# A change to a kernel

A Trainium2 kernel in Tile for eight cores. Each change is traced through the code before it is run; then its result is given, and at the end why.

## The inputs

From the reference program:

~~~python
kernel_name = 'mk_seq_preln_d1_jaxref_r8_9670b2'
~~~

The reference program's inputs, by name, type and shape, before any split over the cores:

~~~text
L0_attn_x: bfloat16 [16, 256, 128]
L0_attn_Wq: bfloat16 [128, 128]
L0_attn_Wk: bfloat16 [128, 128]
L0_attn_Wv: bfloat16 [128, 128]
L0_attn_Wo: bfloat16 [128, 128]
L0_ffn_Wqkv: bfloat16 [6, 128, 3072]
L0_ffn_q_scale: bfloat16 [6, 64]
L0_ffn_k_scale: bfloat16 [6, 64]
L0_ffn_Wo: bfloat16 [6, 1024, 128]
L0_ffn_ln_g: bfloat16 [6, 128]
L0_ffn_ln_b: bfloat16 [6, 128]
L0_ffn_W1: bfloat16 [6, 128, 682]
L0_ffn_b1: bfloat16 [6, 682]
L0_ffn_W2: bfloat16 [6, 341, 128]
L0_ffn_b2: bfloat16 [6, 128]
~~~

## The kernel

This version passes the check below.

~~~python
import contextlib
import math
import ml_dtypes
import numpy as np
from concourse import mybir
from concourse.alu_op_type import AluOpType as Alu
F32 = mybir.dt.float32
BF = mybir.dt.bfloat16
Act = mybir.ActivationFunctionType
AX = mybir.AxisListType
DEPTH = 6
NEG = -1.0e30
def input_shard_spec():
    return {"L0_attn_x": (("core_a", "core_b", "hbm"), None, None)}
def _consts():
    cols = {}
    parts = []
    def add(name, arr):
        a = np.zeros((128, arr.shape[1]), np.float32)
        a[: arr.shape[0]] = arr
        o = sum(p.shape[1] for p in parts)
        cols[name] = (o, arr.shape[1])
        parts.append(a)
    add("ident", np.eye(128))
    add("ones", np.full((128, 128), 1.0 / 128))
    p = np.arange(128)
    E = np.zeros((128, 8, 128))
    Fm = np.zeros((128, 8, 128))
    for c in range(8):
        for half in range(2):
            E[half * 64:(half + 1) * 64, c, 2 * c + half] = 1
            Fm[2 * c + half, c, half * 64:(half + 1) * 64] = 1
    add("E", E.reshape(128, 1024))
    add("F", Fm.reshape(128, 1024))
    e2 = np.zeros((128, 2))
    e2[:64, 0] = 1
    e2[64:, 1] = 1
    add("e2", e2)
    m = np.zeros((128, 2, 4, 2, 32), np.float32)
    a = p % 32
    b = np.arange(32)
    m[:, :, :, 0, :] = np.where(b[None, :] < a[:, None], NEG, 0)[:, None, None]
    m[:, :, :, 1, :] = np.where(b[None, :] > a[:, None], NEG, 0)[:, None, None]
    m[:32, 0, :, 0, :] = NEG
    add("lmask", m.reshape(128, 512))
    tri = np.where(p[None, :] > p[:, None], NEG, 0)
    add("tri", tri)
    return np.concatenate(parts, 1).astype(ml_dtypes.bfloat16), cols
def _rope():
    half = np.arange(0, 64, 2, dtype=np.float64)
    inv = 1.0 / 10000.0 ** (half / 64)
    t = np.arange(256, dtype=np.float64)
    fr = t[:, None] * inv[None, :]
    base = (half + 0.4 * 64) / (1.4 * 64)
    power = (t - 128) / 16
    sc = base[None, :] ** power[:, None]
    cos, sin = np.cos(fr), np.sin(fr)
    out = np.zeros((128, 4, 256), np.float32)
    for which in range(2):
        s = sc if which == 0 else 1.0 / sc
        C = np.concatenate([cos * s, cos * s], 1).T
        S = np.concatenate([-sin * s, sin * s], 1).T
        out[:64, 2 * which] = C
        out[64:, 2 * which] = C
        out[:64, 2 * which + 1] = S
        out[64:, 2 * which + 1] = S
    return out.reshape(128, 1024)
def kernel(tc, ins, outs):
    with contextlib.ExitStack() as es:
        _Kernel(tc, ins, outs, es).run()
CH = [(0, 128), (128, 256), (341, 469), (469, 597), (256, 341), (597, 682)]
LNS = 65536.0
class _Kernel:
    def __init__(self, tc, ins, outs, es):
        self.tc, self.nc, self.ins, self.out = tc, tc.nc, ins, outs[0]
        self.cst = es.enter_context(tc.sbuf_pool(name="cst", bufs=1))
        self.wp = es.enter_context(tc.sbuf_pool(name="wp", bufs=3))
        self.wk = es.enter_context(tc.sbuf_pool(name="wk", bufs=2))
        self.ps = es.enter_context(tc.psum_pool(name="ps", bufs=3))
        self.W = {}
    def bank(self, tag, name, dt=F32):
        bufs = {"u": 3, "s": 3, "o": 2}[tag]
        return self.ps.tile([128, 512 if dt == F32 else 1024], dt, name=name, tag="ps_" + tag, bufs=bufs)
    def C(self, name, rows=128):
        o, n = self.cc[name]
        return self.cb[:rows, o:o + n]
    def pc(self, i, l):
        return self.pcol[:, i, l:l + 1]
    def setup(self):
        nc, ins, cst = self.nc, self.ins, self.cst
        cb_np, self.cc = _consts()
        cdram = nc.inline_tensor(cb_np, name="cbf")
        rdram = nc.inline_tensor(_rope(), name="rope")
        nc.scalar.preload_act_table_set("natural_log_exp_and_others")
        self.xrow = cst.tile([128, 2, 2, 128], BF, name="xrow")
        self.cb = cst.tile([128, cb_np.shape[1]], BF, name="cb")
        self.w0 = cst.tile([128, 4, 128], BF, name="w0")
        nc.sync.dma_start(self.xrow[:, 0], ins["L0_attn_x"][0, :, :].rearrange("(p i) d -> p i d", i=2))
        nc.scalar.dma_start(self.cb[:, 0:256], cdram[:, 0:256])
        for i, n in enumerate(["Wq", "Wk", "Wv", "Wo"]):
            (nc.sync if i % 2 else nc.scalar).dma_start(self.w0[:, i, :], ins["L0_attn_" + n][:, :])
        nc.sync.dma_start(self.xrow[:, 1], ins["L0_attn_x"][1, :, :].rearrange("(p i) d -> p i d", i=2))
        nc.sync.dma_start(self.cb[:, 256:], cdram[:, 256:])
        NR = 128 * 4 + 128 + 128 + 682 + 128
        prow = cst.tile([6, NR], BF, name="prow")
        off = 0
        poff = {}
        for key, src in (("qs", "L0_ffn_q_scale"), ("ks", "L0_ffn_k_scale")):
            poff[key] = off
            for r in range(2):
                nc.gpsimd.dma_start(prow[:, off + 64 * r:off + 64 * r + 64], ins[src][:, :])
            off += 128
            poff[key + "s"] = off
            for r in range(2):
                nc.gpsimd.dma_start(prow[:, off + 64 * r:off + 64 * r + 32], ins[src][:, 32:64])
                nc.gpsimd.dma_start(prow[:, off + 64 * r + 32:off + 64 * r + 64], ins[src][:, 0:32])
            off += 128
        for key, src, n in (("g", "L0_ffn_ln_g", 128), ("b", "L0_ffn_ln_b", 128), ("b1", "L0_ffn_b1", 682),
                            ("b2", "L0_ffn_b2", 128)):
            poff[key] = off
            nc.gpsimd.dma_start(prow[:, off:off + n], ins[src][:, :])
            off += n
        self.prow, self.poff = prow, poff
        self.rope = cst.tile([128, 4, 256], F32, name="rope")
        self.load_layer(0)
        nc.sync.dma_start(self.rope[:], rdram[:, :].rearrange("p (a b) -> p a b", a=4))
        self.load_layer(1)
        self.load_layer(2)
        self.epsb = cst.tile([128, 1], F32, name="epsb")
        nc.vector.memset(self.epsb[:], 1e-5)
        self.kb = cst.tile([128, 2], F32, name="kb")
        nc.vector.memset(self.kb[:, 0:1], 0.5 * math.log(LNS))
        nc.vector.memset(self.kb[:, 1:2], 0.5 * math.log(LNS) + math.log(8.0))
        self.xs = {}
        for b in range(2):
            for k in range(2):
                t = cst.tile([128, 256], BF, name="xs%d%d" % (b, k))
                nc.vector.memset(t[64:128, 0:1], 0.0)
                self.xs[b, k] = t
        self.rk = []
        for b in range(2):
            t = cst.tile([128, 256], BF, name="rk%d" % b)
            nc.vector.memset(t[:], 0.0)
            self.rk.append(t)
        self.x1 = [cst.tile([128, 256], F32, name="x1_%d" % b) for b in range(2)]
        self.sres = [cst.tile([128, 256], F32, name="sres%d" % b) for b in range(2)]
        self.mine = cst.tile([128, 2, 256], BF, name="mine")
        self.every = cst.tile([128, 8, 512], BF, name="every")
        self.w0T = cst.tile([128, 4, 128], BF, name="w0T")
        self.w0p = cst.tile([128, 2, 16, 32], BF, name="w0p")
        nc.vector.memset(self.w0p[:], 0.0)
    def params(self):
        nc = self.nc
        pst = self.bank("s", "pst")
        self.pcol = self.cst.tile([128, 13, 6], F32, name="pcol")
        self.lnb = self.cst.tile([128, 6], BF, name="lnb")
        specs = [("qs", 0, 128), ("qss", 0, 128), ("ks", 0, 128), ("kss", 0, 128), ("g", 0, 128), ("b", 0, 128),
                 ("b2", 0, 128)] + [("b1", a, b) for a, b in CH]
        for i, (k, a, b) in enumerate(specs):
            nc.tensor.matmul(pst[:b - a, i * 6:i * 6 + 6], self.prow[:, self.poff[k] + a:self.poff[k] + b],
                             self.ident[:6, :6], start=True, stop=True)
        nc.vector.tensor_copy(self.pcol[:, 0:11, :], pst[:, 0:66].rearrange("p (a b) -> p a b", b=6))
        nc.vector.tensor_copy(self.pcol[:85, 11:13, :], pst[:85, 66:78].rearrange("p (a b) -> p a b", b=6))
        nc.vector.tensor_copy(self.lnb[:], self.pcol[:, 5, :])
    def load_layer(self, l):
        if l >= DEPTH:
            return
        nc, wp, ins = self.nc, self.wp, self.ins
        w = {}
        w["qkv"] = wp.tile([128, 3072], BF, name="qkv")
        nc.sync.dma_start(w["qkv"][:], ins["L0_ffn_Wqkv"][l, :, :])
        w["o"] = wp.tile([128, 8, 128], BF, name="wo")
        src = ins["L0_ffn_Wo"][l, :, :].rearrange("(g j d) n -> j d g n", g=4, j=4)
        for j in range(4):
            half, k = j // 2, j % 2
            nc.sync.dma_start(w["o"][half * 64:half * 64 + 64, k * 4:k * 4 + 4, :], src[j])
        w["1"] = wp.tile([128, 682], BF, name="w1")
        nc.sync.dma_start(w["1"][:], ins["L0_ffn_W1"][l, :, :])
        w["2"] = wp.tile([128, 3, 128], BF, name="w2")
        nc.sync.dma_start(w["2"][:, 0:2, :], ins["L0_ffn_W2"][l, 0:256, :].rearrange("(c p) n -> p c n", p=128))
        nc.sync.dma_start(w["2"][:85, 2, :], ins["L0_ffn_W2"][l, 256:341, :])
        self.W[l] = w
    def prep_layer(self, l, eng):
        if l >= DEPTH:
            return
        nc, wp, w = self.nc, self.wp, self.W[l]
        w["qkB"] = wp.tile([128, 32, 64], BF, name="qkB", bufs=2)
        qk = w["qkv"][:, 0:2048].rearrange("p (h two d) -> p h two d", two=2, d=32)
        eng.tensor_copy(w["qkB"][:, :, 0:32], qk[:, :, 1, :])
        eng.tensor_copy(w["qkB"][:, :, 32:64], qk[:, :, 0, :])
        w["tab"] = wp.tile([128, 4, 256], BF, name="tab", bufs=2)
        for i in (2, 3, 0, 1):
            eng.tensor_scalar(w["tab"][:, i, :], self.rope[:, i, :], self.pc(i, l), None, Alu.mult)
        w["1g"] = wp.tile([128, 682], BF, name="w1g", bufs=2)
        eng.tensor_scalar(w["1g"][:], w["1"][:], self.pc(4, l), None, Alu.mult)
        pb = self.bank("s", "pb")
        for i, (a, b) in enumerate(CH):
            nc.tensor.matmul(pb[:b - a, i:i + 1], w["1"][:, a:b], self.lnb[:, l:l + 1], start=True, stop=True)
        w["bias"] = wp.tile([128, 6], F32, name="bias")
        nc.vector.tensor_tensor(w["bias"][:, 0:4], pb[:, 0:4], self.pcol[:, 7:11, l], Alu.add)
        nc.vector.tensor_tensor(w["bias"][:85, 4:6], pb[:85, 4:6], self.pcol[:85, 11:13, l], Alu.add)
    def layernorm(self, b, src_b, src_sub, out_dt):
        nc, wk = self.nc, self.wk
        pm = self.bank("s", "pm")
        nc.tensor.matmul(pm[:, 0:256], self.ones, src_b, start=True, stop=True)
        xc = wk.tile([128, 256], out_dt, name="xc%s%d" % ("f" if out_dt == F32 else "b", b))
        nc.vector.tensor_tensor(xc[:], src_sub, pm[:, 0:256], Alu.subtract)
        sq = wk.tile([128, 256], BF, name="lnsq%d" % b)
        nc.vector.tensor_tensor(sq[:], xc[:], xc[:], Alu.mult)
        nc.tensor.matmul(pm[:, 256:512], self.ones, sq[:], start=True, stop=True)
        ve = wk.tile([128, 256], F32, name="ve%d" % b)
        nc.scalar.activation(ve[:], pm[:, 256:512], Act.Ln, bias=self.epsb[:])
        rs = wk.tile([128, 256], out_dt, name="rs%s%d" % ("f" if out_dt == F32 else "b", b))
        nc.scalar.activation(rs[:], ve[:], Act.Exp, scale=-0.5)
        return xc, rs
    def shift(self, b, k):
        nc, xs, s = self.nc, self.xs[b, k], self.sres[b]
        nc.vector.tensor_copy(xs[0:64, :], s[0:64, :])
        nc.vector.tensor_copy(xs[64:128, 1:256], s[64:128, 0:255])
        return xs
    def w0_prep(self):
        nc = self.nc
        pw = self.bank("s", "pw", BF)
        for i in range(4):
            nc.tensor.transpose(pw[:, i * 128:(i + 1) * 128], self.w0[:, i, :], self.ident)
        nc.vector.tensor_copy(self.w0T[:], pw[:, 0:512].rearrange("p (a b) -> p a b", a=4))
        nc.vector.tensor_copy(self.w0p[:, :, :, 0:8], self.w0T[:, 0:2, :].rearrange("p a (h d) -> p a h d", d=8))
    def first(self, b):
        nc, wk, ident = self.nc, self.wk, self.ident
        pxt = self.bank("s", "pxt", BF)
        for i in range(2):
            nc.tensor.transpose(pxt[:, i * 128:(i + 1) * 128], self.xrow[:, b, i, :], ident)
        x0 = wk.tile([128, 256], F32, name="x0_%d" % b, bufs=1)
        xb0 = wk.tile([128, 256], BF, name="xb0_%d" % b, bufs=1)
        pv_ = pxt[:, 0:256].rearrange("p (i q) -> p q i", i=2)
        nc.vector.tensor_copy(xb0[:].rearrange("p (q i) -> p q i", i=2), pv_)
        nc.scalar.copy(x0[:].rearrange("p (q i) -> p q i", i=2), pv_)
        yield 1.0
        xc, rs = self.layernorm(b, xb0[:], x0[:], BF)
        xn = wk.tile([128, 256], BF, name="xn0_%d" % b, bufs=1)
        nc.vector.tensor_tensor(xn[:], xc[:], rs[:], Alu.mult)
        yield 1.5
        if b == 0:
            self.w0_prep()
        qkT = wk.tile([128, 2, 4, 256], BF, name="qkT%d" % b, bufs=1, tag="kt%d" % b)
        for g2 in range(2):
            for which in range(2):
                pq = self.bank("u", "pq")
                for k in range(2):
                    g = g2 * 2 + k
                    nc.tensor.matmul(pq[:, k * 256:(k + 1) * 256],
                                     self.w0p[:, which, 4 * g:4 * g + 4, :].rearrange("p a b -> p (a b)"), xn[:],
                                     start=True, stop=True)
                dst = qkT[:, which, 2 * g2:2 * g2 + 2, :].rearrange("p a b -> p (a b)")
                if which == 0:
                    nc.scalar.activation(dst, pq[:], Act.Copy, scale=1.0 / math.sqrt(8.0))
                else:
                    nc.vector.tensor_copy(dst, pq[:])
            yield 1.0
        v9 = wk.tile([128, 2, 16, 9], BF, name="v9_%d" % b, bufs=1)
        nc.gpsimd.memset(v9[:], 1.0)
        pvv = self.bank("u", "pvv")
        for t in range(2):
            nc.tensor.matmul(pvv[:, t * 128:(t + 1) * 128], xn[:, t * 128:(t + 1) * 128], self.w0T[:, 2, :],
                             start=True, stop=True)
        nc.vector.tensor_copy(v9[:, :, :, 0:8], pvv[:, 0:256].rearrange("p (t h d) -> p t h d", t=2, d=8))
        yield 0.5
        po = self.bank("o", "po0")
        nmx = wk.tile([128, 16, 3], F32, name="nmx%d" % b, bufs=1)
        nm1 = wk.tile([128, 16], F32, name="nm1_%d" % b, bufs=1)
        S, P = {}, {}
        def scores(h):
            s = S[h] = self.bank("u", "s0")
            g, j = h // 4, h % 4
            r = slice(32 * j, 32 * j + 8)
            tri2 = self.C("tri").unsqueeze(1).to_broadcast([128, 2, 128])
            nc.tensor.matmul(s[:, 0:512].rearrange("p (a b) -> p a b", b=256)[:, :, 0:128], self.ident, tri2, start=True,
                             stop=False, skip_group_check=True)
            nc.tensor.matmul(s[:, 0:128], qkT[r, 0, g, 0:128], qkT[r, 1, g, 0:128], start=False, stop=False,
                             skip_group_check=True)
            nc.tensor.matmul(s[:, 128:384], qkT[r, 0, g, 128:256], qkT[r, 1, g, 0:256], start=False, stop=True,
                             skip_group_check=True)
            nc.vector.tensor_reduce(nmx[:, h, :], s[:, 0:384].rearrange("p (a b) -> p a b", a=3), AX.X, Alu.max,
                                    negate=True)
            nc.vector.tensor_tensor(nm1[:, h:h + 1], nmx[:, h, 1:2], nmx[:, h, 2:3], Alu.min)
        def soft(h):
            if h % 2 == 0:
                P[h // 2] = wk.tile([128, 1024], BF, name="P0_%d" % b, tag="P%d" % b)[:, 0:768].rearrange("p (a b) -> p a b", a=2)
            p = P[h // 2]
            s = S.pop(h)
            nc.scalar.activation(p[:, h % 2, 0:128], s[:, 0:128], Act.Exp, bias=nmx[:, h, 0:1])
            nc.scalar.activation(p[:, h % 2, 128:384], s[:, 128:384], Act.Exp, bias=nm1[:, h:h + 1])
        def pv(hp):
            p = P.pop(hp)
            ptp = self.bank("s", "ptp", BF)
            for i in range(6):
                nc.tensor.transpose(ptp[:, i * 128:(i + 1) * 128], p[:, i // 3, (i % 3) * 128:(i % 3 + 1) * 128],
                                    ident)
            pt = wk.tile([128, 1280], BF, name="pt0_%d" % b, tag="PT%d" % b)[:, 0:768].rearrange("p (a b) -> p a b", a=2)
            dst = pt.rearrange("p a b -> p (a b)")
            if hp % 3 == 2:
                nc.scalar.copy(dst, ptp[:, 0:768])
            else:
                nc.vector.tensor_copy(dst, ptp[:, 0:768])
            for k in range(2):
                h = 2 * hp + k
                o0 = po[:, h * 9:h * 9 + 9]
                o1 = po[:, 144 + h * 9:144 + h * 9 + 9]
                nc.tensor.matmul(o0, pt[:, k, 0:128], v9[:, 0, h, :], start=True, stop=True)
                nc.tensor.matmul(o1, pt[:, k, 128:256], v9[:, 0, h, :], start=True, stop=False)
                nc.tensor.matmul(o1, pt[:, k, 256:384], v9[:, 1, h, :], start=False, stop=True)
        for h in range(16 + 4):
            if h < 16:
                scores(h)
            if 2 <= h < 18:
                soft(h - 2)
            if h >= 4 and h % 2 == 0 and h - 4 < 16:
                pv((h - 4) // 2)
            yield 1.0
        aT = wk.tile([128, 256], BF, name="aT%d" % b, bufs=1)
        pat = self.bank("s", "pat", BF)
        rd = wk.tile([128, 2, 16], F32, name="rd0_%d" % b, bufs=1)
        pov = po[:, 0:288].rearrange("p (t h d) -> p t h d", t=2, d=9)
        nc.vector.reciprocal(rd[:], pov[:, :, :, 8])
        ar = wk.tile([128, 2, 16, 8], BF, name="ar0_%d" % b, bufs=1)
        for t in range(2):
            nc.vector.tensor_tensor(ar[:, t], pov[:, t, :, 0:8], rd[:, t].unsqueeze(2).to_broadcast([128, 16, 8]),
                                    Alu.mult)
            nc.tensor.transpose(pat[:, t * 128:(t + 1) * 128], ar[:, t].rearrange("p h d -> p (h d)"), ident)
        nc.vector.tensor_copy(aT[:], pat[:, 0:256])
        yield 1.0
        py0 = self.bank("s", "py0")
        nc.tensor.matmul(py0[:, 0:256], self.w0T[:, 3, :], aT[:], start=True, stop=True)
        x1 = self.x1[b]
        nc.vector.tensor_tensor(x1[:], x0[:], py0[:, 0:256], Alu.add)
        nc.vector.tensor_copy(xb0[:], x1[:])
        yield 1.0
        xc, rs = self.layernorm(b, xb0[:], x1[:], F32)
        nc.vector.tensor_tensor(self.sres[b][:], xc[:], rs[:], Alu.mult)
        yield 1.0
    def layer(self, b, l):
        nc, wk, ident, w = self.nc, self.wk, self.ident, self.W[l]
        qkv, qkB, tab = w["qkv"], w["qkB"], w["tab"]
        xs = self.shift(b, 0)
        yield 0.5
        kt = wk.tile([128, 8, 256], BF, name="kt%d" % b, bufs=1, tag="kt%d" % b)
        kh = kt
        qt = wk.tile([128, 8, 256], BF, name="qt%d" % b, bufs=1)
        sq = {}
        def unit(which, c):
            base = 1024 * which + c * 128
            p = self.bank("u", "pAB")
            nc.tensor.matmul(p[:, 0:256], qkv[:, base:base + 128], xs[:], start=True, stop=True)
            nc.tensor.matmul(p[:, 256:512], qkB[:, which * 16 + 2 * c:which * 16 + 2 * c + 2, :].rearrange(
                "p a b -> p (a b)"), xs[:], start=True, stop=True)
            if c % 2:
                ab = wk.tile([128, 512], BF, name="ab%d" % b, bufs=3)
                nc.scalar.copy(ab[:], p[:])
            else:
                ab = p
            if c % 4 == 0:
                sq[which, c // 4] = wk.tile([128, 4, 256], BF, name="sq%d" % b)
            nc.scalar.activation(sq[which, c // 4][:, c % 4, :], p[:, 0:256], Act.Square)
            u = wk.tile([128, 512], BF, name="u%d" % b, bufs=3)
            nc.vector.tensor_tensor(u[:], ab[:], tab[:, 2 * which:2 * which + 2, :].rearrange("p a b -> p (a b)"),
                                    Alu.mult)
            nc.gpsimd.tensor_tensor((qt if which == 0 else kt)[:, c, :], u[:, 0:256], u[:, 256:512], Alu.add)
        for c in range(8):
            unit(1, c)
            yield 0.8
            if c == 3:
                pss = self.bank("s", "pssk")
            if c % 4 == 3:
                for k in range(c - 3, c + 1):
                    nc.tensor.matmul(pss[:, 0:256], self.C("E")[:, k * 128:(k + 1) * 128], sq[1, k // 4][:, k % 4, :],
                                     start=(k == 0), stop=(k == 7))
        ssk = wk.tile([16, 256], F32, name="ssk%d" % b, bufs=1)
        nc.vector.tensor_scalar(ssk[:], pss[:16, 0:256], 1e-24, None, Alu.max)
        lnk = wk.tile([16, 256], F32, name="lnk%d" % b, bufs=1)
        nc.scalar.activation(lnk[:], ssk[:], Act.Ln, scale=LNS)
        rk = self.rk[b]
        nc.scalar.activation(rk[:16, :], lnk[:], Act.Exp, scale=-0.5, bias=self.kb[:16, 0:1])
        yield 0.8
        v4 = wk.tile([128, 8, 256], BF, name="v4_%d" % b, bufs=1)
        wv = qkv[:, 2048:3072].rearrange("p (g j d) -> p j g d", g=4, j=4)
        def values(w2):
            pv = self.bank("u", "pv4")
            for wi in range(2):
                for j in range(4):
                    wd = 2 * w2 + wi
                    nc.tensor.matmul(pv[32 * j:32 * j + 32, wi * 256:wi * 256 + 256],
                                     xs[:, 32 * wd:32 * wd + 32], wv[:, j], start=True, stop=True)
            nc.scalar.copy(v4[:, 2 * w2:2 * w2 + 2, :].rearrange("p a b -> p (a b)"), pv[:])
        def khat(c2):
            pr = self.bank("u", "pr")
            for k in range(2):
                c = 2 * c2 + k
                nc.tensor.matmul(pr[:, k * 256:(k + 1) * 256], self.C("F")[:, c * 128:(c + 1) * 128], rk[:],
                                 start=True, stop=True)
            v = lambda t: t[:, 2 * c2:2 * c2 + 2, :].rearrange("p a b -> p (a b)")
            nc.vector.tensor_tensor(v(kh), v(kt), pr[:], Alu.mult)
        rq = wk.tile([128, 2, 2, 8], F32, name="rq%d" % b, bufs=1)
        def rqn(gp):
            pq = self.bank("s", "pssq")
            pqv = pq[:, 0:16].rearrange("p (h a) -> p h a", h=2)
            for c in range(4):
                for t in range(2):
                    nc.tensor.matmul(pqv[:, :, t * 4 + c], sq[0, gp][:, c, t * 128:(t + 1) * 128], self.C("e2"),
                                     start=True, stop=True)
            ssq = wk.tile([128, 16], F32, name="ssq%d" % b)
            nc.vector.tensor_scalar(ssq[:], pq[:, 0:16], 1e-24, None, Alu.max)
            lnq = wk.tile([128, 16], F32, name="lnq%d" % b)
            nc.scalar.activation(lnq[:], ssq[:], Act.Ln, scale=LNS)
            nc.scalar.activation(rq[:, gp].rearrange("p a b -> p (a b)"), lnq[:], Act.Exp, scale=-0.5,
                                 bias=self.kb[:, 1:2])
        Ps, Pns, PTs, Ss = {}, {}, {}, {}
        def s1(gp, half):
            pS = self.bank("s", "pS")
            nc.tensor.matmul(pS[:], ident, self.C("lmask"), start=True, stop=False, skip_group_check=True)
            hp = slice(64 * half, 64 * half + 64)
            for wd in range(8):
                t, gq = wd // 4, wd % 4
                for c4 in range(4):
                    c = 4 * gp + c4
                    col = (t * 4 + c4) * 64
                    o = slice(32 * gq, 32 * gq + 32)
                    lo = 32 if wd == 0 else 0
                    nc.tensor.matmul(pS[o, col + lo:col + 64], qt[hp, c, 32 * wd:32 * wd + 32],
                                     kh[hp, c, 32 * wd - 32 + lo:32 * wd + 32], start=False, stop=False,
                                     skip_group_check=True)
            nm = wk.tile([128, 8], BF, name="nm%d" % b)
            nc.vector.tensor_reduce(nm[:], pS[:].rearrange("p (a b) -> p a b", b=64), AX.X, Alu.max, negate=True)
            Ss[gp, half] = pS, nm
        def s2(gp, half):
            pS, nm = Ss.pop((gp, half))
            if half == 0:
                Ps[gp] = wk.tile([128, 1024], BF, name="P%d" % b, tag="P%d" % b)[:].rearrange("p (x a h b) -> p x a h b", x=2, a=8, h=2)
            P = Ps[gp]
            nc.tensor.matmul(pS[:], ident, nm[:].unsqueeze(2).to_broadcast([128, 8, 64]), start=False, stop=True,
                             skip_group_check=True)
            sc = wk.tile([128, 8, 64], BF, name="sc%d" % b)
            nc.vector.tensor_tensor(sc[:], pS[:].rearrange("p (a k) -> p a k", k=64),
                                    rq[:, gp, half, :].unsqueeze(2).to_broadcast([128, 8, 64]), Alu.mult)
            nc.scalar.activation(P[:, :, :, half, :].rearrange("p x a b -> p a x b"),
                                 sc[:].rearrange("p a (x b) -> p a x b", x=2), Act.Exp)
        def norm(gp):
            P = Ps.pop(gp)
            den = wk.tile([128, 16], F32, name="den%d" % b)
            P3 = P.rearrange("p x a h b -> p x (a h) b")
            nc.vector.tensor_reduce(den[:], P3.rearrange("p x a b -> p a x b"), AX.XY, Alu.add)
            rden = wk.tile([128, 16], F32, name="rden%d" % b)
            nc.vector.reciprocal(rden[:], den[:])
            Pn = wk.tile([128, 2, 16, 32], BF, name="Pn%d" % b)
            for x_ in range(2):
                nc.gpsimd.tensor_tensor(Pn[:, x_], P3[:, x_], rden[:].unsqueeze(2).to_broadcast([128, 16, 32]),
                                        Alu.mult)
            Pns[gp] = Pn
        def trans(gp):
            Pn = Pns.pop(gp)
            pT = self.bank("s", "pT", BF)
            PT = wk.tile([128, 1280], BF, name="PT%d" % b, tag="PT%d" % b)
            for x_ in range(2):
                for t in range(2):
                    for gh in range(2):
                        a = (t * 2 + gh) * 4
                        o = gh * 512 + (1 - x_) * 256 + t * 128
                        nc.tensor.transpose(pT[:, o:o + 128], Pn[:, x_, a:a + 4, :].rearrange("p a b -> p (a b)"),
                                            ident)
            nc.vector.tensor_copy(PT[:, 0:1024], pT[:])
            PTs[gp] = PT
        OT = wk.tile([128, 2, 4, 256], BF, name="OT%d" % b, bufs=1)
        def pvs(gp):
            PT = PTs.pop(gp)
            pO = [self.bank("o", "pO%d" % k) for k in range(2)]
            for gh in range(2):
                g = 2 * gp + gh
                for wd in range(8):
                    for j in range(4):
                        r = slice(32 * j, 32 * j + 32)
                        st = v4[r, wd, g * 64:g * 64 + 64]
                        po = pO[j % 2][64 * (j // 2):64 * (j // 2) + 64, gh * 256:(gh + 1) * 256]
                        base = gh * 512 + 32 * wd
                        if wd == 7:
                            mv = PT[r, base:base + 32]
                            o_ = po[:, 32 * wd:32 * wd + 32]
                        else:
                            mv = PT[r, base:base + 576].rearrange("p (a k) -> p a k", k=288)[:, :, 0:32]
                            o_ = po[:, 32 * wd:32 * wd + 64].rearrange("p (a k) -> p a k", a=2)
                        nc.tensor.matmul(o_, st, mv, start=(wd == 0 and gh == 0), stop=(wd == 7),
                                         skip_group_check=True)
            for k in range(2):
                nc.scalar.copy(OT[:, k, 2 * gp:2 * gp + 2, :].rearrange("p a b -> p (a b)"), pO[k][:])
        for i in range(4):
            values(i)
            yield 0.5
        for c in range(4):
            unit(0, c)
            if c % 2:
                khat(c // 2)
            yield 1.0
        rqn(0)
        for c in range(4, 8):
            unit(0, c)
            if c % 2:
                khat(c // 2)
            else:
                s1(0, c // 2 - 2)
            yield 1.0
            if c == 5:
                s2(0, 0)
        s2(0, 1)
        rqn(1)
        yield 1.0
        s1(1, 0)
        norm(0)
        yield 1.5
        s1(1, 1)
        s2(1, 0)
        yield 1.5
        s2(1, 1)
        trans(0)
        yield 1.5
        norm(1)
        pvs(0)
        yield 1.5
        py = self.bank("s", "py")
        trans(1)
        for i in range(4):
            nc.tensor.matmul(py[:, 0:256], w["o"][:, (i // 2) * 4 + i % 2, :], OT[:, i // 2, i % 2, :], start=(i == 0), stop=False)
        yield 1.0
        pvs(1)
        yield 1.5
        for i in range(4):
            nc.tensor.matmul(py[:, 0:256], w["o"][:, (i // 2) * 4 + 2 + i % 2, :], OT[:, i // 2, 2 + i % 2, :], start=False, stop=(i == 3))
        sres = self.sres[b]
        nc.vector.tensor_tensor(sres[:], sres[:], py[:, 0:256], Alu.add)
        x2 = self.shift(b, 1)
        yield 1.0
        xc, rs = self.layernorm(b, x2[:], x2[:], BF)
        xn = wk.tile([128, 256], BF, name="xn%d" % b, bufs=1)
        nc.vector.tensor_tensor(xn[:], xc[:], rs[:], Alu.mult)
        yield 1.0
        hid = wk.tile([128, 3, 256], BF, name="hid%d" % b, bufs=1)
        pags, ges = [], []
        for i, (ia, ig) in enumerate(((0, 2), (1, 3), (4, 5))):
            (a0, a1), (g0, g1) = CH[ia], CH[ig]
            n = a1 - a0
            pag = self.bank("u", "pag")
            nc.tensor.matmul(pag[:n, 256:512], w["1g"][:, g0:g1], xn[:], start=True, stop=True)
            nc.tensor.matmul(pag[:n, 0:256], w["1g"][:, a0:a1], xn[:], start=True, stop=True)
            ge = wk.tile([128, 256], BF, name="ge%d" % b, bufs=3)
            nc.scalar.activation(ge[:n], pag[:n, 256:512], Act.Gelu, bias=w["bias"][:n, ig:ig + 1])
            nc.vector.scalar_tensor_tensor(hid[:n, i, :], pag[:n, 0:256], w["bias"][:n, ia:ia + 1], ge[:n], Alu.add,
                                           Alu.mult)
        nc.scalar.preload_act_table_set("natural_log_exp_and_others")
        yield 1.5
        pf = self.bank("s", "pf")
        for i, n in enumerate((128, 128, 85)):
            nc.tensor.matmul(pf[:, 0:256], w["2"][:n, i, :], hid[:n, i, :], start=(i == 0), stop=(i == 2))
        nc.vector.scalar_tensor_tensor(sres[:], pf[:, 0:256], self.pc(6, l), sres[:], Alu.add, Alu.add)
        if b == 1:
            self.load_layer(l + 3)
            self.prep_layer(l + 2, nc.gpsimd)
        yield 1.0
    def last(self, b):
        nc, wk = self.nc, self.wk
        fin = wk.tile([128, 2, 128], BF, name="fin%d" % b, bufs=1)
        tv = lambda t: t[:].rearrange("p (q i) -> p i q", i=2)
        nc.vector.tensor_tensor(fin[:], tv(self.x1[b]), tv(self.sres[b]), Alu.add)
        pfin = self.bank("s", "pfin", BF)
        for i in range(2):
            nc.tensor.transpose(pfin[:, i * 128:(i + 1) * 128], fin[:, i, :], self.ident)
        nc.vector.tensor_copy(self.mine[:, b, :], pfin[:, 0:256])
        yield 1.0
    def stream(self, b):
        yield from self.first(b)
        for l in range(DEPTH):
            yield from self.layer(b, l)
        yield from self.last(b)
    def run(self):
        nc, tc = self.nc, self.tc
        self.setup()
        self.ident, self.ones = self.C("ident"), self.C("ones")
        def extra(g):
            first = True
            n = 0
            for c in g:
                yield c
                n += 1
                if n == 8:
                    self.params()
                    self.prep_layer(0, nc.vector)
                    self.prep_layer(1, nc.gpsimd)
        streams = [extra(self.stream(0)), self.stream(1)]
        t = [0.0, OFFSET]
        with tc.manual_schedule(engines=MANUAL):
            while streams[0] is not None or streams[1] is not None:
                b = min((i for i in range(2) if streams[i] is not None), key=lambda i: t[i])
                try:
                    t[b] += next(streams[b])
                except StopIteration:
                    streams[b] = None
        every = self.every
        with tc.collective(replica_groups=[list(range(8))], shared_outs=[every[:]], sems=1) as col:
            (recv,) = col.sems
            col.remote_dma_broadcast_einops(every[:], self.mine[:].rearrange("p a b -> p (a b)"), remote_sem=recv,
                                            repeat="R p f -> S p R f")
            col.wait_inc(recv, 16, acquire=[every[:]])
        for b in range(2):
            (nc.sync if b else nc.scalar).dma_start(
                self.out[:, :, :].rearrange("(r s) (p i) d -> s p r (i d)", s=2, i=2)[b],
                every[:, :, b * 256:(b + 1) * 256])
OFFSET = 22.0
MANUAL = {mybir.EngineType.Activation}
~~~

## The check

Each version is built for the chip and then run in the instruction-level simulator with its race detector on. The run must end, and the outputs must be finite and agree with the reference within bounds. A version can fail by a data race, a semaphore race, a deadlock, NaN or inf, wrong values, a read of memory that it has not written, or a refusal by the build. The simulator fills memory that was never written with NaN and refuses most reads of bytes that still belong to an earlier tile. Tile gives a tile its slot at its first write; tiles of one tag take their slots in the order in which the code first writes them, while other ready work may be reordered; a deadlock over slots is found when the kernel is built.

## Change 1, to the kernel above

~~~diff
--- before.py
+++ after.py
@@ -78,9 +78,18 @@
         self.wk = es.enter_context(tc.sbuf_pool(name="wk", bufs=2))
         self.ps = es.enter_context(tc.psum_pool(name="ps", bufs=3))
         self.W = {}
+        self.last_tab = None
     def bank(self, tag, name, dt=F32):
         bufs = {"u": 3, "s": 3, "o": 2}[tag]
         return self.ps.tile([128, 512 if dt == F32 else 1024], dt, name=name, tag="ps_" + tag, bufs=bufs)
+    def tab_op(self, ins):
+        if self.last_tab is not None:
+            self.tc.add_manual_dep(ins.ins, self.last_tab.ins.name, mybir.DependencyInfo(
+                mybir.DependencyClass.NoSync, mybir.DependencyReason.DATA), reason="table order")
+        self.last_tab = ins
+        return ins
+    def act(self, *a, **k):
+        return self.tab_op(self.nc.scalar.activation(*a, **k))
     def C(self, name, rows=128):
         o, n = self.cc[name]
         return self.cb[:rows, o:o + n]
@@ -91,7 +100,7 @@
         cb_np, self.cc = _consts()
         cdram = nc.inline_tensor(cb_np, name="cbf")
         rdram = nc.inline_tensor(_rope(), name="rope")
-        nc.scalar.preload_act_table_set("natural_log_exp_and_others")
+        self.tab_op(nc.scalar.preload_act_table_set("natural_log_exp_and_others"))
         self.xrow = cst.tile([128, 2, 2, 128], BF, name="xrow")
         self.cb = cst.tile([128, cb_np.shape[1]], BF, name="cb")
         self.w0 = cst.tile([128, 4, 128], BF, name="w0")
@@ -139,7 +148,7 @@
                 self.xs[b, k] = t
         self.rk = []
         for b in range(2):
-            t = cst.tile([128, 256], BF, name="rk%d" % b)
+            t = cst.tile([128, 2, 256], BF, name="rk%d" % b)
             nc.vector.memset(t[:], 0.0)
             self.rk.append(t)
         self.x1 = [cst.tile([128, 256], F32, name="x1_%d" % b) for b in range(2)]
@@ -209,9 +218,9 @@
         nc.vector.tensor_tensor(sq[:], xc[:], xc[:], Alu.mult)
         nc.tensor.matmul(pm[:, 256:512], self.ones, sq[:], start=True, stop=True)
         ve = wk.tile([128, 256], F32, name="ve%d" % b)
-        nc.scalar.activation(ve[:], pm[:, 256:512], Act.Ln, bias=self.epsb[:])
+        self.act(ve[:], pm[:, 256:512], Act.Ln, bias=self.epsb[:])
         rs = wk.tile([128, 256], out_dt, name="rs%s%d" % ("f" if out_dt == F32 else "b", b))
-        nc.scalar.activation(rs[:], ve[:], Act.Exp, scale=-0.5)
+        self.act(rs[:], ve[:], Act.Exp, scale=-0.5)
         return xc, rs
     def shift(self, b, k):
         nc, xs, s = self.nc, self.xs[b, k], self.sres[b]
@@ -288,8 +297,8 @@
                 P[h // 2] = wk.tile([128, 1024], BF, name="P0_%d" % b, tag="P%d" % b)[:, 0:768].rearrange("p (a b) -> p a b", a=2)
             p = P[h // 2]
             s = S.pop(h)
-            nc.scalar.activation(p[:, h % 2, 0:128], s[:, 0:128], Act.Exp, bias=nmx[:, h, 0:1])
-            nc.scalar.activation(p[:, h % 2, 128:384], s[:, 128:384], Act.Exp, bias=nm1[:, h:h + 1])
+            self.act(p[:, h % 2, 0:128], s[:, 0:128], Act.Exp, bias=nmx[:, h, 0:1])
+            self.act(p[:, h % 2, 128:384], s[:, 128:384], Act.Exp, bias=nm1[:, h:h + 1])
         def pv(hp):
             p = P.pop(hp)
             ptp = self.bank("s", "ptp", BF)
@@ -365,22 +374,17 @@
             nc.vector.tensor_tensor(u[:], ab[:], tab[:, 2 * which:2 * which + 2, :].rearrange("p a b -> p (a b)"),
                                     Alu.mult)
             nc.gpsimd.tensor_tensor((qt if which == 0 else kt)[:, c, :], u[:, 0:256], u[:, 256:512], Alu.add)
-        for c in range(8):
-            unit(1, c)
-            yield 0.8
-            if c == 3:
-                pss = self.bank("s", "pssk")
-            if c % 4 == 3:
-                for k in range(c - 3, c + 1):
-                    nc.tensor.matmul(pss[:, 0:256], self.C("E")[:, k * 128:(k + 1) * 128], sq[1, k // 4][:, k % 4, :],
-                                     start=(k == 0), stop=(k == 7))
-        ssk = wk.tile([16, 256], F32, name="ssk%d" % b, bufs=1)
-        nc.vector.tensor_scalar(ssk[:], pss[:16, 0:256], 1e-24, None, Alu.max)
-        lnk = wk.tile([16, 256], F32, name="lnk%d" % b, bufs=1)
-        nc.scalar.activation(lnk[:], ssk[:], Act.Ln, scale=LNS)
         rk = self.rk[b]
-        nc.scalar.activation(rk[:16, :], lnk[:], Act.Exp, scale=-0.5, bias=self.kb[:16, 0:1])
-        yield 0.8
+        def rkn(gp):
+            pss = self.bank("s", "pssk")
+            for k in range(4 * gp, 4 * gp + 4):
+                nc.tensor.matmul(pss[:, 0:256], self.C("E")[:, k * 128:(k + 1) * 128], sq[1, gp][:, k % 4, :],
+                                 start=(k % 4 == 0), stop=(k % 4 == 3))
+            ssk = wk.tile([8, 256], F32, name="ssk%d" % b)
+            nc.vector.tensor_scalar(ssk[:], pss[:8, 0:256], 1e-24, None, Alu.max)
+            lnk = wk.tile([8, 256], F32, name="lnk%d" % b)
+            self.act(lnk[:], ssk[:], Act.Ln, scale=LNS)
+            self.act(rk[:8, gp, :], lnk[:], Act.Exp, scale=-0.5, bias=self.kb[:8, 0:1])
         v4 = wk.tile([128, 8, 256], BF, name="v4_%d" % b, bufs=1)
         wv = qkv[:, 2048:3072].rearrange("p (g j d) -> p j g d", g=4, j=4)
         def values(w2):
@@ -395,7 +399,7 @@
             pr = self.bank("u", "pr")
             for k in range(2):
                 c = 2 * c2 + k
-                nc.tensor.matmul(pr[:, k * 256:(k + 1) * 256], self.C("F")[:, c * 128:(c + 1) * 128], rk[:],
+                nc.tensor.matmul(pr[:, k * 256:(k + 1) * 256], self.C("F")[:, c % 4 * 128:(c % 4 + 1) * 128], rk[:, c // 4, :],
                                  start=True, stop=True)
             v = lambda t: t[:, 2 * c2:2 * c2 + 2, :].rearrange("p a b -> p (a b)")
             nc.vector.tensor_tensor(v(kh), v(kt), pr[:], Alu.mult)
@@ -410,8 +414,8 @@
             ssq = wk.tile([128, 16], F32, name="ssq%d" % b)
             nc.vector.tensor_scalar(ssq[:], pq[:, 0:16], 1e-24, None, Alu.max)
             lnq = wk.tile([128, 16], F32, name="lnq%d" % b)
-            nc.scalar.activation(lnq[:], ssq[:], Act.Ln, scale=LNS)
-            nc.scalar.activation(rq[:, gp].rearrange("p a b -> p (a b)"), lnq[:], Act.Exp, scale=-0.5,
+            self.act(lnq[:], ssq[:], Act.Ln, scale=LNS)
+            self.act(rq[:, gp].rearrange("p a b -> p (a b)"), lnq[:], Act.Exp, scale=-0.5,
                                  bias=self.kb[:, 1:2])
         Ps, Pns, PTs, Ss = {}, {}, {}, {}
         def s1(gp, half):
@@ -441,20 +445,19 @@
             sc = wk.tile([128, 8, 64], BF, name="sc%d" % b)
             nc.vector.tensor_tensor(sc[:], pS[:].rearrange("p (a k) -> p a k", k=64),
                                     rq[:, gp, half, :].unsqueeze(2).to_broadcast([128, 8, 64]), Alu.mult)
-            nc.scalar.activation(P[:, :, :, half, :].rearrange("p x a b -> p a x b"),
+            self.act(P[:, :, :, half, :].rearrange("p x a b -> p a x b"),
                                  sc[:].rearrange("p a (x b) -> p a x b", x=2), Act.Exp)
-        def norm(gp):
-            P = Ps.pop(gp)
-            den = wk.tile([128, 16], F32, name="den%d" % b)
-            P3 = P.rearrange("p x a h b -> p x (a h) b")
-            nc.vector.tensor_reduce(den[:], P3.rearrange("p x a b -> p a x b"), AX.XY, Alu.add)
-            rden = wk.tile([128, 16], F32, name="rden%d" % b)
+        def norm(gp, half, eng):
+            P = Ps[gp]
+            if half == 0:
+                Pns[gp] = wk.tile([128, 2, 8, 2, 32], BF, name="Pn%d" % b)
+            den = wk.tile([128, 8], F32, name="den%d" % b)
+            nc.vector.tensor_reduce(den[:], P[:, :, :, half, :].rearrange("p x a b -> p a x b"), AX.XY, Alu.add)
+            rden = wk.tile([128, 8], F32, name="rden%d" % b)
             nc.vector.reciprocal(rden[:], den[:])
-            Pn = wk.tile([128, 2, 16, 32], BF, name="Pn%d" % b)
-            for x_ in range(2):
-                nc.gpsimd.tensor_tensor(Pn[:, x_], P3[:, x_], rden[:].unsqueeze(2).to_broadcast([128, 16, 32]),
-                                        Alu.mult)
-            Pns[gp] = Pn
+            eng.tensor_tensor(Pns[gp][:, :, :, half, :].rearrange("p x a b -> p a x b"),
+                              P[:, :, :, half, :].rearrange("p x a b -> p a x b"),
+                              rden[:].unsqueeze(2).unsqueeze(3).to_broadcast([128, 8, 2, 32]), Alu.mult)
         def trans(gp):
             Pn = Pns.pop(gp)
             pT = self.bank("s", "pT", BF)
@@ -462,9 +465,9 @@
             for x_ in range(2):
                 for t in range(2):
                     for gh in range(2):
-                        a = (t * 2 + gh) * 4
+                        a = (t * 2 + gh) * 2
                         o = gh * 512 + (1 - x_) * 256 + t * 128
-                        nc.tensor.transpose(pT[:, o:o + 128], Pn[:, x_, a:a + 4, :].rearrange("p a b -> p (a b)"),
+                        nc.tensor.transpose(pT[:, o:o + 128], Pn[:, x_, a:a + 2, :, :].rearrange("p a h b -> p (a h b)"),
                                             ident)
             nc.vector.tensor_copy(PT[:, 0:1024], pT[:])
             PTs[gp] = PT
@@ -490,46 +493,68 @@
                                          skip_group_check=True)
             for k in range(2):
                 nc.scalar.copy(OT[:, k, 2 * gp:2 * gp + 2, :].rearrange("p a b -> p (a b)"), pO[k][:])
-        for i in range(4):
-            values(i)
-            yield 0.5
+        for c in range(4):
+            unit(1, c)
+            yield 1.0
         for c in range(4):
             unit(0, c)
-            if c % 2:
-                khat(c // 2)
+            if c == 1:
+                rkn(0)
             yield 1.0
         rqn(0)
-        for c in range(4, 8):
-            unit(0, c)
-            if c % 2:
-                khat(c // 2)
-            else:
-                s1(0, c // 2 - 2)
-            yield 1.0
-            if c == 5:
-                s2(0, 0)
+        khat(0)
+        unit(1, 4)
+        yield 1.0
+        khat(1)
+        unit(1, 5)
+        yield 1.0
+        s1(0, 0)
+        unit(1, 6)
+        yield 1.0
+        s1(0, 1)
+        s2(0, 0)
+        unit(1, 7)
+        yield 1.0
         s2(0, 1)
+        norm(0, 0, nc.gpsimd)
+        unit(0, 4)
+        yield 1.0
+        norm(0, 1, nc.gpsimd)
+        rkn(1)
+        unit(0, 5)
+        yield 1.0
+        values(0)
+        unit(0, 6)
+        yield 1.0
+        values(1)
+        trans(0)
+        unit(0, 7)
+        yield 1.0
+        khat(2)
         rqn(1)
+        khat(3)
         yield 1.0
         s1(1, 0)
-        norm(0)
-        yield 1.5
         s1(1, 1)
+        values(2)
+        yield 1.0
         s2(1, 0)
-        yield 1.5
+        values(3)
+        yield 1.0
         s2(1, 1)
-        trans(0)
-        yield 1.5
-        norm(1)
+        norm(1, 0, nc.gpsimd)
+        yield 1.0
         pvs(0)
-        yield 1.5
+        yield 1.0
+        norm(1, 1, nc.vector)
         py = self.bank("s", "py")
+        yield 1.0
         trans(1)
         for i in range(4):
             nc.tensor.matmul(py[:, 0:256], w["o"][:, (i // 2) * 4 + i % 2, :], OT[:, i // 2, i % 2, :], start=(i == 0), stop=False)
         yield 1.0
         pvs(1)
-        yield 1.5
+        yield 1.0
         for i in range(4):
             nc.tensor.matmul(py[:, 0:256], w["o"][:, (i // 2) * 4 + 2 + i % 2, :], OT[:, i // 2, 2 + i % 2, :], start=False, stop=(i == 3))
         sres = self.sres[b]
@@ -549,10 +574,10 @@
             nc.tensor.matmul(pag[:n, 256:512], w["1g"][:, g0:g1], xn[:], start=True, stop=True)
             nc.tensor.matmul(pag[:n, 0:256], w["1g"][:, a0:a1], xn[:], start=True, stop=True)
             ge = wk.tile([128, 256], BF, name="ge%d" % b, bufs=3)
-            nc.scalar.activation(ge[:n], pag[:n, 256:512], Act.Gelu, bias=w["bias"][:n, ig:ig + 1])
+            self.act(ge[:n], pag[:n, 256:512], Act.Gelu, bias=w["bias"][:n, ig:ig + 1])
             nc.vector.scalar_tensor_tensor(hid[:n, i, :], pag[:n, 0:256], w["bias"][:n, ia:ia + 1], ge[:n], Alu.add,
                                            Alu.mult)
-        nc.scalar.preload_act_table_set("natural_log_exp_and_others")
+        self.tab_op(nc.scalar.preload_act_table_set("natural_log_exp_and_others"))
         yield 1.5
         pf = self.bank("s", "pf")
         for i, n in enumerate((128, 128, 85)):
@@ -593,7 +618,7 @@
                     self.prep_layer(1, nc.gpsimd)
         streams = [extra(self.stream(0)), self.stream(1)]
         t = [0.0, OFFSET]
-        with tc.manual_schedule(engines=MANUAL):
+        if True:
             while streams[0] is not None or streams[1] is not None:
                 b = min((i for i in range(2) if streams[i] is not None), key=lambda i: t[i])
                 try:
@@ -611,4 +636,3 @@
                 self.out[:, :, :].rearrange("(r s) (p i) d -> s p r (i d)", s=2, i=2)[b],
                 every[:, :, b * 256:(b + 1) * 256])
 OFFSET = 22.0
-MANUAL = {mybir.EngineType.Activation}
~~~

### Trace

1. Hunks in order.
- `__init__`, `tab_op`, `act`: chain preloads and chosen activations by a manual NoSync edge.
- `rk%d` grows from [128,256] to [128,2,256]; the memset still covers it.
- `layernorm`, `soft`, `rqn`, `s2` and Gelu now go through `self.act`.
- The K loop and its single `pss` group go; `rkn(gp)` makes two groups, with [8,256] `ssk` and `lnk`.
- `khat` indexes F by `c % 4` and rk by `c // 4`.
- `norm` is split by half; `Pn` becomes [128,2,8,2,32]; `trans` slices it as (a h b).
- The layer body is reordered, and `manual_schedule` and `MANUAL` go.

2. The chain. Each call adds an edge from the current instruction to the previous one's name, in tracing order. Can that close a cycle with slots? The risky tags are `ps_s` (3), `ps_u` (3) and `ps_o` (2), shared by both streams. First the times: `first` yields 1+1.5+2+0.5+20+3 = 28 in total. A layer yields 0.5+4+4+9, reaching 17.5 at the `s1(1,0)` segment, and ends at 29. Stream 1 lags by 22, so when stream 0 is at layer offset 10.5, stream 1 is at 17.5 of its previous layer.

3. `ps_s` at that point. Stream 0 at 10.5 does `s1(0,0)` and holds one bank; stream 1 at 17.5 does `s1(1,0)`, `s1(1,1)` and holds two. That is all 3. At the next tick stream 0 goes first on a tie and writes `s1(0,1)`, a fourth `pS`. Does it starve? A slot comes free when `s2(0,0)` or `s2(1,0)` finishes `nc.vector.tensor_tensor(sc[:], pS[:]...`. That needs a PE matmul and a vector op, no new `ps_s` tile, and no chained Exp first. PE and VectorE are not under a manual order here, so ready `s2` work can go ahead. No cycle is visible.

4. `ps_o`. `po0` of stream 1 is first written at h = 4, time 22+6+4 = 32, and read last by the segment at 48. Stream 0's first `pvs(0)` takes two banks at 28+20.5 = 48.5. It follows in trace order. `ps_u`: the score loop keeps two `s0` tiles over a yield, leaving one for a `pAB`, `pv4`, `pr` or `pag`, each consumed within its own segment. Both hold.

5. `sq%d`, two slots. First writes per layer: (1,0), (0,0), then (1,1) at `unit(1,4)`, then (0,1) at `unit(0,4)`. The third needs (1,0) free; its last reader is `rkn(0)`, emitted at c == 1 of the Q loop. The fourth needs (0,0) free; `rqn(0)` is before it. The next layer's first needs (1,1), read by `rkn(1)`, after `unit(0,4)`. All readers precede.

6. Producers before reads. `khat(0)` and `khat(1)` come after `rkn(0)` and before `s1(0,0)`. `khat(2)` and `khat(3)` come after `rkn(1)` and before `s1(1,0)`. `values(0..3)` all come before `pvs(0)`. `norm(1,0)` and `norm(1,1)` come before `trans(1)`, and `trans(1)` before `pvs(1)`. No read meets unwritten bytes.

7. `Pn`. Formerly the flat index was 2a+h with start (t·2+gh)·4; now a starts at (t·2+gh)·2 and two a by two h are taken. For t = 1, gh = 1: 12 formerly, a = 6 now, flat 12. Equal. `norm` on gpsimd reads P and `rden`, both SBUF tiles from `wk`, so the Trainium skill's PSUM page ban on GpSimd is not touched. The broadcast [128,8,2,32] matches "p a x b".

8. `rkn` by hand. `_consts` sets `E[half * 64:(half + 1) * 64, c, 2 * c + half] = 1`: block c sends its two heads to output rows 2c and 2c+1.
- gp = 0: k = 0..3, blocks 0..3, rows 0..7. `pss[:8]` holds the eight sums. Right.
- gp = 1: k = 4..7 with `self.C("E")[:, k * 128:(k + 1) * 128]`, so blocks 4..7 and rows 8..15. `start=(k % 4 == 0)` opens at k = 4. Rows 0..7 get zero from each of the four blocks.

9. Are rows 8..15 fetched anywhere? `nc.vector.tensor_scalar(ssk[:], pss[:8, 0:256], 1e-24, None, Alu.max)` reads rows 0..7 only. So for gp = 1 `ssk` is 1e-24 everywhere. The rows are written by the matmul (as zeros), so this is not an unwritten read.

10. Is the mistake cancelled by F? `Fm[2 * c + half, c, ...]` with `c % 4` takes rows 0..7 of `rk[:, 1, :]`. Those come from `self.act(rk[:8, gp, :], ...)`, the floor values. F agrees with an 8-row layout; E does not produce it for gp = 1. The fault stands.

11. Size of the error. Ln(65536·1e-24) = about -44.2; Exp(22.1 + 0.5·ln 65536 = 5.55) = about 1e12. Hence `kh` for c = 4..7 is raw k times 1e12 rather than a unit vector. Finite so far in bf16 and fp32.

12. Does softmax keep it finite? `s1(1, half)` gives scores around 1e12 times q·k; the mask at -1e30 still dominates. The row maximum goes to `nm`, a BF tile, then is added by the identity matmul. Rounding a maximum of that size to bf16 leaves a residue of up to about 2^-9 of it, around 1e9, and for many rows it is positive. `sc` multiplies by `rq`, about 8/|q|, and `s2` takes Exp of it with no clamp. An argument far above 88 exceeds fp32, and P becomes inf.

13. Consequence: `den` = inf, `rden` = 0, and `norm` computes inf·0 = NaN in `Pn`. The transposes and `pvs(1)` carry it into `OT`, `py`, `sres` and the output. This is in layer 0, on any schedule with ordinary data.

14. Other operands. `lnk[8,256]` with `kb[:8, 0:1]` matches in partitions. `rk` grows 512 bytes per partition for each stream. The value returned by `preload_act_table_set` must have `.ins`; the code does not show this.

15. Weighing. The slot tie in step 3 appears to resolve. The certain fault is the E block index in `rkn(1)`: the norms land in rows 8..15 while rows 0..7 are read. The floor gives a 1e12 factor, and the bf16 maximum cannot cancel it, so Exp overflows. The forecast is inf or NaN, ahead of a mere mismatch; finite wrong values remain only if Exp were to saturate.

Verdict before the run: it produces NaN or inf (chance of passing: 3 in 100).

### Result

The version produced NaN or inf.

~~~text
concourse.bass_interp.WorkerFailure: Worker process crashed during simulation: 1 (exit code 1), 2 (exit code 1), 3 (exit code 1), 4 (exit code 1), 5 (exit code 1), 6 (exit code 1), 7 (exit code 1), 8 (exit code 1)
Worker 1 raised bass_rust.NonfiniteError: dt.bfloat16@sc0_1305_set:[[512, 128], [1, 512]]_acted has 534 nonfinite elements, 0.8148193359375%
(The other workers' errors are in this exception's `raised`, and on stderr.)
~~~

## Trying a fix

Steps 8 to 12 found it. The suffix `_acted` on `sc0_1305_set` likely marks the Exp result in `s2`. Its 534 nonfinite elements are about half of 128 × 8 row groups, as positive bf16 residues would give. `rkn(1)` must index E by `k % 4`, matching `khat`.

~~~diff
--- before.py
+++ after.py
@@ -379,5 +379,5 @@
             pss = self.bank("s", "pssk")
             for k in range(4 * gp, 4 * gp + 4):
-                nc.tensor.matmul(pss[:, 0:256], self.C("E")[:, k * 128:(k + 1) * 128], sq[1, gp][:, k % 4, :],
+                nc.tensor.matmul(pss[:, 0:256], self.C("E")[:, k % 4 * 128:(k % 4 + 1) * 128], sq[1, gp][:, k % 4, :],
                                  start=(k % 4 == 0), stop=(k % 4 == 3))
             ssk = wk.tile([8, 256], F32, name="ssk%d" % b)
~~~

With E blocks 0 to 3 in both calls, the eight sums land in rows 0..7, which `ssk`, `rk[:8, gp, :]` and F with `c % 4` all use. The scores return to unit-key size and Exp stays finite. No tile, slot or edge changes, and the build already passed. What remains is a race or mismatch in the later layers that the early stop hid; the normalisation split and transpose indices agree, so a pass is expected. Chance of passing: 90 in 100.

The patched version passed the check.

The run confirms that, with E indexed by `k % 4`, the whole changed version stays finite and agrees with the reference; the patched version was not run on a chip. It cures the fault, since both calls of `rkn` now fill the rows they read. It gives up no overlap and no part of the change, and no other place shows the slip. The reordering and the activation chain were not tested alone.

## Why change 1 failed

The deciding rule is the code's: the rows that the E block fills must be the rows that are read. The earlier kernel was safe because one group over all eight blocks filled rows 0 to 15 and `pss[:16, 0:256]` was read.

A chip would be harmed too: the same matmuls lose the key norms for heads in chunks 4 to 7. Whether its Exp gives inf there was not run.

The trace in hindsight. The forecast was right, for the right cause; steps 8 to 12 decided it.

Step 4 is false in two numbers. "22+6+4 = 32" should be 22+5+4 = 31, since 1+1.5+2+0.5 = 5 precedes the score loop. "the segment at 48" should be 22+5+20 = 47. Stream 0's `pvs(0)` at 48.5 still follows both, so its conclusion stands.

Step 12's "2^-9" should be 2^-8, since bf16 keeps eight significant bits; the overflow follows all the same. Step 3's "no chained Exp first" is false as worded: the multiply into `sc` reads `rq`, which the chained Exp of `rqn` writes. That Exp is traced before the tie, so the step's conclusion stands.

The patched version passed. That settles, for the check, the slot tie of step 3 and the `.ins` doubt of step 14. Step 13's later NaN was not reached: the run stopped at `sc0`.

To carry over. When one accumulation over constant selector blocks is split into groups that each read the low rows, check that every group's block index restarts on the producing selector (E) as well as on the consuming one (F).
